# A change to a kernel

A Trainium2 kernel in Tile for eight cores. Each change is traced through the code before it is run; then its result is given, and at the end why.

## The inputs

From the reference program:

~~~python
kernel_name = 'mk_recurrent_d1_jaxref_r8_9c4b99'
~~~

The reference program's inputs, by name, type and shape, before any split over the cores:

~~~text
L0_attn_u: bfloat16 [2, 1024, 512]
L0_attn_Lambda_ri: bfloat16 [64, 2]
L0_attn_p_ri: bfloat16 [64, 2]
L0_attn_q_ri: bfloat16 [64, 2]
L0_attn_Vc_ri: bfloat16 [64, 64, 2]
L0_attn_Ct_ri: bfloat16 [1, 64, 2]
L0_attn_Bp: bfloat16 [64, 1]
L0_attn_D: bfloat16 [1]
L0_attn_log_step: bfloat16 [1]
L0_ffn_w1: bfloat16 [1376, 512]
L0_ffn_w3: bfloat16 [1376, 512]
L0_ffn_w2: bfloat16 [512, 1376]
L0_ffn_lora_A1: bfloat16 [16, 512]
L0_ffn_lora_B1: bfloat16 [1376, 16]
L0_ffn_lora_A3: bfloat16 [16, 512]
L0_ffn_lora_B3: bfloat16 [1376, 16]
L0_ffn_lora_A2: bfloat16 [16, 1376]
L0_ffn_lora_B2: bfloat16 [512, 16]
~~~

## The kernel

This version passes the check below.

~~~python
import contextlib
import math
import ml_dtypes
import numpy as np
import concourse.bass as bass
import concourse.tile as tile
from concourse import mybir
from concourse.libnrt import (
    PhysicalAddress,
    get_dma_mask_from_physical,
    logical_to_physical_core_id,
)
F32 = mybir.dt.float32
BF16 = mybir.dt.bfloat16
ALU = mybir.AluOpType
ACTF = mybir.ActivationFunctionType
AX = mybir.AxisListType
ENG = mybir.EngineType
DIM, HID, R, NST, L = 512, 1376, 16, 64, 512
U32 = mybir.dt.uint32
SEG = 172
NWARM = 9
GROUP = [list(range(8))]
def input_shard_spec():
    return {"L0_attn_u": ("core_a", ("core_b", "hbm"), None)}
NF = L // 8
W_CS, W_CR, W_TW = 2 * NF, 1, 16
def _tables():
    j = np.arange(NF)
    rows = []
    for rk in range(8):
        f = 16 * rk + j % 16
        l = 128 * (j // 16) + f
        c, sn = np.cos(np.pi * l / L), np.sin(np.pi * l / L)
        cr = c[:, None]
        c = np.where(l == L // 2, 0.0, c)
        cs = np.repeat(np.concatenate([c, sn])[None], NST, axis=0)
        u = np.arange(4)[None, ::-1]
        w = np.exp(1j * np.pi * l / L)[:, None] * np.exp(2j * np.pi * l[:, None] * u / L) / L
        wre = np.stack([w.real, -w.imag], axis=-1)
        wim = np.stack([w.imag, w.real], axis=-1)
        tw = np.concatenate([wre, wim], axis=1).reshape(NF, W_TW)
        ph = 2 * np.pi * f[:, None] * np.arange(128)[None, ::-1] / 128
        rows.append(np.concatenate([cs, cr, tw, np.cos(ph), -np.sin(ph)], axis=1))
    return np.ascontiguousarray(np.concatenate(rows, axis=0).astype(np.float32))
def kernel(tc: tile.TileContext, ins: dict, outs: list) -> None:
    nc = tc.nc
    V, S, G, PE = nc.vector, nc.scalar, nc.gpsimd, nc.tensor
    x_d = ins["L0_attn_u"][0]
    out_d = outs[0].rearrange("b t d -> (b t) d")
    w1, w3, w2 = ins["L0_ffn_w1"], ins["L0_ffn_w3"], ins["L0_ffn_w2"]
    eye = np.eye(128)
    tab_d = nc.inline_tensor(_tables(), name="tab_r")
    id_d = nc.inline_tensor(
        np.concatenate([eye, eye[::-1]], axis=1).astype(ml_dtypes.bfloat16), name="tab_id"
    )
    kpad = nc.dram_tensor("kpad", [1, 128 + L], BF16)
    with (
        tc.sbuf_pool(name="keep", bufs=1) as kp,
        tc.sbuf_pool(name="work", bufs=3) as wk,
        tc.psum_pool(name="ph", bufs=2) as ph,
        tc.psum_pool(name="po", bufs=1) as po,
        tc.psum_pool(name="pt", bufs=2) as pt,
    ):
        def dap(t, off, ap):
            v = t[tuple([slice(0, 1)] + [slice(None)] * (len(t.shape) - 1))]
            return bass.AP(tensor=v.tensor, offset=v.offset + off, ap=ap)
        x = kp.tile([128, 2, DIM], BF16, name="x")
        idj = kp.tile([128, 256], BF16, name="idj")
        ident = idj[:, 0:128]
        x1 = [kp.tile([128, 8, 256], BF16, name=f"x1_{t}") for t in range(2)]
        x1.append(kp.tile([128, 4, 256], BF16, name="x1_2"))
        x3 = [kp.tile([128, 8, 256], BF16, name=f"x3_{t}") for t in range(2)]
        x3.append(kp.tile([128, 4, 256], BF16, name="x3_2"))
        xr = kp.tile([128, 4, 256], BF16, name="xr")
        x2 = kp.tile([128, 17, 348], BF16, name="x2")
        aa = kp.tile([128, DIM], BF16, name="aa")
        bs = [kp.tile([32, 4, 2, 4, R], BF16, name=f"bs{i}") for i in range(2)]
        bl = [kp.tile([44, 8, R], BF16, name=f"bl{i}") for i in range(2)]
        bb = kp.tile([32, 5, 4, 2, 2, 32], BF16, name="bb")
        br = kp.tile([64, 8, 2, 2, 32], BF16, name="br")
        b2 = kp.tile([128, 4, R], BF16, name="b2")
        prm = kp.tile([NST, 4, 2], BF16, name="prm")
        vc = kp.tile([NST, NST, 2], BF16, name="vc")
        bp = kp.tile([NST, NST], BF16, name="bp")
        ls = kp.tile([NST, 1], BF16, name="ls")
        dsk = kp.tile([1, 1], BF16, name="dsk")
        tabs = kp.tile([NST, W_CS + W_CR + W_TW + 256], F32, name="tabs")
        kp32 = kp.tile([128, 4], F32, name="kp32")
        kall = kp.tile([128, 8, 4], F32, name="kall")
        def ldw(eng, xt, w, t):
            for n in range(2):
                for a2 in range(2):
                    p = 64 * n + 32 * a2
                    if t < 2:
                        src = dap(w, (2 * t + n) * DIM + 256 * a2,
                                  [[4 * DIM, 32], [SEG * DIM, 8], [1, 256]])
                    else:
                        src = dap(w, (SEG * n + 128) * DIM + 256 * a2,
                                  [[DIM, 32], [2 * SEG * DIM, 4], [1, 256]])
                    eng.dma_start(out=xt[p : p + 32], in_=src)
        def late(i):
            G.dma_start(
                out=bl[i][:], in_=dap(ins[LB[i]], 128 * R, [[R, 44], [SEG * R, 8], [1, R]])
            )
        LB = ("L0_ffn_lora_B1", "L0_ffn_lora_B3")
        mh = kp.tile([128, 1], F32, name="mh")
        zer = kp.tile([128, 1], F32, name="zer")
        wz = kp.tile([128, 512], BF16, name="wz")
        zro = kp.tile([1, 128], BF16, name="zro")
        xn = kp.tile([128, 2, DIM], BF16, name="xn")
        xnT = [kp.tile([128, 4, 256], BF16, name=f"xnT{i}") for i in range(2)]
        xnS = kp.tile([128, 4, 256], BF16, name="xnS")
        low = kp.tile([128, 256], BF16, name="low")
        lowt = kp.tile([128, 256], F32, name="lowt")
        mk2 = kp.tile([128, 2], F32, name="mk2")
        aT = kp.tile([128, 4, 128], BF16, name="aT")
        bT = kp.tile([128, 2, 6, 128], BF16, name="bT")
        gT = kp.tile([128, 6, 2, 256], BF16, name="gT")
        y1 = [kp.tile([128, 4, 4, 32, 2], BF16, name=f"y1_{t}") for t in range(5)]
        y3 = [kp.tile([128, 4, 4, 32, 2], BF16, name=f"y3_{t}") for t in range(5)]
        yr = kp.tile([128, 4, 4, 32, 2], BF16, name="yr")
        y2f = kp.tile([128, 2, 2, 17, 32, 2], BF16, name="y2f")
        y2b = kp.tile([128, 3, 17, 32], BF16, name="y2b")
        b2x = kp.tile([128, 4, 4, 32], BF16, name="b2x")
        b2T = kp.tile([128, DIM], BF16, name="b2T")
        s_sb = kp.tile([128, L], BF16, name="s_sb")
        s_s1 = kp.tile([128, L], BF16, name="s_s1")
        low2 = kp.tile([128, 256], BF16, name="low2")
        opp = po.tile([128, 2, 2, 256], F32, name="opp")
        ops = [opp[:, t].rearrange("p a b -> p (a b)") for t in range(2)]
        pieces = [(0, 0, 256), (0, 256, 512), (1, 0, 256), (1, 256, 512)]
        res = [kp.tile([128, 8, c1 - c0], BF16, name=f"res{i}") for i, (t, c0, c1) in enumerate(pieces)]
        hl = [slice(0, 64), slice(64, 128)]
        sends = [(0, hl[0]), (0, hl[1]), (1, slice(0, 128)), (2, slice(0, 128)), (3, hl[0]), (3, hl[1])]
        shared = [r[:] for r in res]
        stack = contextlib.ExitStack()
        cc = stack.enter_context(
            tc.collective(replica_groups=GROUP, shared_outs=shared + [kall[:]], sems=len(sends) + 1)
        )
        order = tc.manual_schedule()
        order.__enter__()
        nc.sync.dma_start(out=x[:, 0, :], in_=x_d[0:128, :])
        S.dma_start(out=x[:, 1, :], in_=x_d[128:256, :])
        nc.sync.dma_start(out=idj[:], in_=id_d[:, :])
        V.memset(zer[:], 0.0)
        V.memset(wz[:], 0.0)
        V.memset(mh[:], -0.5)
        V.memset(mk2[:], 0.0)
        for i in range(2):
            for n in range(2):
                V.memset(mk2[64 * n + 32 * i : 64 * n + 32 * i + 32, i : i + 1], 2.0)
        V.memset(aa[0:64], 0.0)
        V.memset(bb[:], 0.0)
        SY = nc.sync
        for i, nm in enumerate(("L0_ffn_lora_A1", "L0_ffn_lora_A3")):
            SY.dma_start(out=aa[32 * i : 32 * i + R, :], in_=ins[nm][:, :])
        for i in range(2):
            SY.dma_start(
                out=bs[i][:].rearrange("j a n t r -> j (a n) (t r)"),
                in_=dap(ins[LB[i]], 0, [[4 * R, 32], [SEG * R, 8], [1, 4 * R]]),
            )
        ldw(SY, x1[0], w1, 0)
        ldw(SY, x3[0], w3, 0)
        ldw(SY, x1[1], w1, 1)
        SY.dma_start(out=dsk[:], in_=dap(ins["L0_attn_D"], 0, [[1, 1], [1, 1]]))
        ldw(SY, x3[1], w3, 1)
        def ldp(i, nm):
            G.dma_start(out=prm[:, i, :], in_=dap(ins["L0_attn_" + nm], 0, [[2, NST], [1, 2]]))
        G.dma_start(out=bp[:], in_=dap(ins["L0_attn_Bp"], 0, [[0, NST], [1, NST]]))
        G.dma_start(out=vc[:], in_=ins["L0_attn_Vc_ri"][:, :, :])
        ldp(1, "p_ri")
        ldp(2, "Ct_ri")
        S.activation(out=zro[:], in_=wz[0:1, 0:128], func=ACTF.Silu)
        pid = S.partition_id()
        S.copy(out=aa[64:128], in_=aa[0:64])
        S.copy(out=bT[:, :, 5], in_=wz[:, 0:256].rearrange("p (i c) -> p i c", i=2))
        S.copy(out=x2[:, 0:16, 344:348], in_=wz[:, 0:64].rearrange("p (a d) -> p a d", d=4))
        def ld2(a):
            SY.dma_start(
                out=x2[32 * a : 32 * a + 32, 0:16, 0:344],
                in_=w2[:, 344 * a : 344 * (a + 1)].rearrange("(b j) o -> j b o", j=32),
            )
        ld2(0)
        ldw(SY, x1[2], w1, 2)
        ld2(1)
        ldw(SY, x3[2], w3, 2)
        ld2(2)
        ld2(3)
        def warm(k, n):
            for i in range(k):
                PE.matmul(ops[0][:, 0:n], lhsT=wz[:, 0:128], rhs=wz[:, 0:n], start=True, stop=True)
        warm(8, 512)
        def mk_aT():
            ap = ph.tile([128, 4, 128], BF16, name="hp")
            for k in range(4):
                for n in range(2):
                    PE.transpose(ap[64 * n : 64 * n + 64, k, :], aa[:, 4 * n + k : DIM : 8], ident)
            S.copy(out=aT[:], in_=ap[:])
        def mk_bT():
            tp = opp[:, 0, 0].bitcast(BF16).rearrange("p (g c) -> p g c", g=4)
            for g in range(4):
                for a in range(4):
                    PE.transpose(
                        tp[:, g, 32 * a : 32 * a + 32],
                        bb[:, g, a].rearrange("j n i r -> j (n i r)"), idj[0:32, 0:32],
                    )
            def evac():
                for i in range(2):
                    S.mul(out=bT[:, i, 0:4], in_=tp, mul=mk2[:, i : i + 1])
            return evac
        mk_aT()
        mvs, rss, ves = [], [], []
        for t in range(2):
            mvs.append(wk.tile([128, 2], F32, name="mv"))
            rss.append(wk.tile([128, 1], F32, name="rs"))
            ves.append(wk.tile([128, 1], F32, name="ve"))
        def stats(t):
            st = wk.tile([128, 6], F32, name="st")
            V.bn_stats(out=st[:], in_=x[:, t, :])
            return st
        def rstd(t, st):
            V.bn_aggr(out=mvs[t][:], in_=st[:])
            V.tensor_scalar_add(out=ves[t][:], in0=mvs[t][:, 1:2], scalar1=1e-5)
            G.tensor_tensor(out=rss[t][:], in0=ves[t][:], in1=mh[:], op=ALU.pow)
        def norm(t):
            V.tensor_scalar(
                out=xn[:, t, :], in0=x[:, t, :], scalar1=mvs[t][:, 0:1], scalar2=rss[t][:],
                op0=ALU.subtract, op1=ALU.mult,
            )
        def flip(y, xt):
            V.transpose(
                y[:].rearrange("p q a j e -> p q a (j e)").bitcast(U32),
                xt.bitcast(U32).rearrange("p a (i q) -> p q a i", q=4),
            )
        def fl(y, xs, u):
            flip(y[u], xs[u // 2][:, slice(u % 2, 8, 2) if u < 4 else slice(0, 4), :])
        rstd(0, stats(0))
        ldp(3, "q_ri")
        st1 = stats(1)
        norm(0)
        rstd(1, st1)
        for i in range(2):
            for n in range(2):
                V.tensor_copy(
                    out=bb[:, 0:4, :, n, i, 0:R],
                    in_=bs[i][:].rearrange("j a v (h n) r -> j n (v h) a r", n=2)[:, n],
                )
        norm(1)
        s4 = S4(nc, kp, pt, prm, vc, bp, ls, dsk, tabs, kpad, idj[:, 128:256])
        s4.vb()
        fl(y1, x1, 0)
        ldp(0, "Lambda_ri")
        G.dma_start(out=ls[:], in_=dap(ins["L0_attn_log_step"], 0, [[0, NST], [1, 1]]))
        T2 = [slice(0, 128), slice(128, 256)]
        FT = slice(0, 256)
        tps = []
        for t in range(2):
            for h in range(2):
                pool, nm = (ph, "hp") if t and h else (pt, "tp")
                tp = pool.tile([128, 4, 128], BF16, name=nm)
                tps.append(tp)
                for k in range(4):
                    for n in range(2):
                        PE.transpose(
                            tp[64 * n : 64 * n + 64, k, :], xn[:, t, 4 * h + k : DIM : 8], ident
                        )
            if t == 0:
                for h in range(2):
                    S.copy(out=xnT[h][:, :, T2[t]], in_=tps[2 * t + h][:])
                S.dma_start(out=tabs[:], in_=tab_d[bass.ds(pid * NF, NF), :])
                bTe = mk_bT()
            else:
                S.copy(out=xnT[0][:, :, T2[1]], in_=tps[2][:])
                V.tensor_copy(out=xnT[1][:, :, T2[1]], in_=tps[3][:])
        bTe()
        fl(y3, x3, 0)
        s4.params()
        def mk_bT2():
            tp = pt.tile([128, 128], BF16, name="tp")
            for a in range(4):
                PE.transpose(
                    tp[:, 32 * a : 32 * a + 32],
                    bb[:, 4, a].rearrange("j n i r -> j (n i r)"), idj[0:32, 0:32],
                )
            for i in range(2):
                S.mul(out=bT[:, i, 4], in_=tp[:], mul=mk2[:, i : i + 1])
        def mk_bT3():
            tr = pt.tile([128, 128], BF16, name="tp")
            for m in range(8):
                PE.transpose(
                    tr[:, 16 * m : 16 * m + 12],
                    br[32:44, m].rearrange("j n i r -> j (n i r)"), idj[32:44, 32:44],
                )
            for i in range(2):
                S.mul(
                    out=bT[:, i, 5].rearrange("p (m j) -> p m j", j=16)[:, :, 0:12],
                    in_=tr[:].rearrange("p (m j) -> p m j", j=16)[:, :, 0:12],
                    mul=mk2[:, i : i + 1],
                )
        def mk_low():
            lps = [pt.tile([128, 256], F32, name="tp") for n in range(2)]
            for k in range(4):
                for n in range(2):
                    q = slice(64 * n, 64 * n + 64)
                    PE.matmul(
                        lps[n][:], lhsT=aT[q, k, :], rhs=xnT[n][q, k, :], start=k == 0, stop=k == 3,
                        tile_position=(64 * n, 0),
                    )
            S.copy(out=lowt[:], in_=lps[0][:])
            return lambda: V.tensor_tensor(out=low[:], in0=lps[1][:], in1=lowt[:], op=ALU.add)
        def main(hp, y, i, ts=FT, st=None):
            st = i == 0 if st is None else st
            for k in range(8):
                for n in range(2):
                    q = slice(64 * n, 64 * n + 64)
                    PE.matmul(
                        hp[:, n, i, ts], lhsT=y[q, k // 2, :, :, k % 2].rearrange("p a j -> p (a j)"),
                        rhs=xnT[k // 4][q, k % 4, ts], start=k == 0 and st, stop=False, tile_position=(64 * n, 0),
                        skip_group_check=True,
                    )
        def lora(hp, g, n, i, m, ts):
            p = slice(64 * n, 64 * n + 64)
            PE.matmul(
                hp[:, n, m, ts], lhsT=bT[p, i, 2 * (g % 2) + g // 2 if g < 4 else g, :], rhs=low[p, ts], start=False, stop=True,
                tile_position=(64 * n, 0), skip_group_check=True,
            )
        def acts(hp, u, ts, e):
            sg = wk.tile([128, 2, 256], BF16, name="sg")
            h3 = wk.tile([128, 2, 256], BF16, name="h3")
            if u < 5:
                S.activation(out=sg[:, :, ts], in_=hp[:, :, 0, ts], func=ACTF.Silu)
                S.copy(out=h3[:, :, ts], in_=hp[:, :, 1, ts])
                return lambda: e.tensor_tensor(
                    out=gT[:, u, :, ts], in0=h3[:, :, ts], in1=sg[:, :, ts], op=ALU.mult
                )
            S.activation(out=sg[:, 0, ts], in_=hp[:, 0, 0, ts], func=ACTF.Silu)
            S.copy(out=h3[:, 0, ts], in_=hp[:, 1, 0, ts])
            return lambda: e.tensor_tensor(
                out=gT[:, 5, 0, ts], in0=h3[:, 0, ts], in1=sg[:, 0, ts], op=ALU.mult
            )
        hps = {}
        def loras_mm(u, ts=FT):
            hp = hps[u]
            if u < 5:
                for i in range(2):
                    for n in range(2):
                        lora(hp, u, n, i, i, ts)
            else:
                for n in range(2):
                    lora(hp, u, n, n, 0, ts)
        def loras(u, ts=FT, e=V):
            loras_mm(u, ts)
            return acts(hps[u], u, ts, e)
        def new(u):
            hps[u] = opp if u == 2 else ph.tile([128, 2, 2, 256], F32, name="hp")
        def xns(t):
            tp = pt.tile([128, 4, 128], BF16, name="tp")
            for k in range(4):
                PE.transpose(tp[:, k, :], xn[:, t, 128 * k : 128 * k + 128], ident)
            S.copy(out=xnS[:, :, t * 128 : (t + 1) * 128], in_=tp[:])
        new(0)
        main(hps[0], y1[0], 0, T2[0])
        main(hps[0], y1[0], 0, T2[1], False)
        mlow = mk_low()
        brf = br[:].rearrange("p a b c d -> p (a b c d)")
        for h in range(2):
            S.copy(out=brf[:, 512 * h : 512 * h + 512], in_=wz[0:64, :])
        S.copy(out=x2[:, 16, 0:348], in_=wz[:, 0:348])
        main(hps[0], y3[0], 1)
        fl(y1, x1, 1)
        mlow()
        fl(y3, x3, 1)
        new(1)
        main(hps[1], y1[1], 0)
        loras_mm(0)
        fl(y1, x1, 2)
        s4.skip()
        s4.grid()
        fl(y3, x3, 2)
        m0 = acts(hps[0], 0, FT, G)
        S.copy(out=xr[:].rearrange("p a d -> p (a d)")[:, 0:512], in_=wz[:])
        S.copy(out=xr[:].rearrange("p a d -> p (a d)")[:, 512:1024], in_=wz[:])
        for i, w in enumerate((w1, w3)):
            for a2 in range(2):
                for n in range(2):
                    p = 64 * i + 32 * a2 + 16 * n
                    SY.dma_start(
                        out=xr[p : p + 12],
                        in_=dap(w, (SEG * n + 160) * DIM + 256 * a2,
                                [[DIM, 12], [2 * SEG * DIM, 4], [1, 256]]),
                    )
        main(hps[1], y3[1], 1)
        def w2c(g, n):
            if g < 4:
                return y2f[:, g % 2, g // 2, :, :, n]
            return y2b[:, n if g == 4 else 2]
        chunks = [(g, n) for g in range(5) for n in range(2)] + [(5, 0)]
        fin = [kp.tile([128, c1 - c0], BF16, name=f"fin{i}") for i, (t, c0, c1) in enumerate(pieces)]
        def conv(t):
            spt = pt.tile([128, L], F32, name="tp")
            for m in range(4):
                PE.matmul(
                    spt[:, 128 * m :], lhsT=xnS[:, m, T2[t]],
                    rhs=s4.hrev[:, L - 1 : 128 * m - 1 if m else None : -1],
                    start=m == 0, stop=m == 3, skip_group_check=True,
                )
            return spt
        def down_low(l2):
            for i in range(11):
                g, n = chunks[i]
                q = 32 * (i % 4)
                PE.matmul(
                    l2[q : q + 32, :], lhsT=w2c(g, n)[:, 16, :], rhs=gT[:, g, n],
                    start=i < 4, stop=i > 6, tile_position=(0, q),
                    skip_group_check=True,
                )
        def bank(pc):
            return (hps[6] if pc % 2 else opp)[:, pc // 2, 0]
        def dmain(pc, i0, i1):
            t, c0, c1 = pieces[pc]
            for i in range(i0, i1):
                g, n = chunks[i]
                PE.matmul(
                    bank(pc), lhsT=gT[:, g, n, T2[t]],
                    rhs=w2c(g, n)[:, c0 // 32 : c1 // 32, :], start=i == 0, stop=False,
                )
        def dlow(pc):
            t, c0, c1 = pieces[pc]
            PE.matmul(bank(pc), lhsT=low2[:, T2[t]], rhs=b2T[:, c0:c1], start=False, stop=True)
        def down(pc, sv):
            t, c0, c1 = pieces[pc]
            op = bank(pc)
            sg2 = wk.tile([128, DIM], BF16, name="sg2")
            n = c1 - c0
            S.activation(out=sg2[:, 0:n], in_=op, func=ACTF.Silu)
            pr = wk.tile([128, DIM], BF16, name="pr")
            def tail():
                V.tensor_tensor(
                    out=pr[:, 0:n], in0=sg2[:, 0:n], in1=sv[:, c0:c1], op=ALU.mult
                )
                V.tensor_tensor(out=fin[pc][:], in0=pr[:, 0:n], in1=x[:, t, c0:c1], op=ALU.add)
            return tail
        xf = x2[:].bitcast(U32)
        def flip2(v, k):
            V.transpose(
                y2f[:, v, k].rearrange("p b j e -> p b (j e)").bitcast(U32),
                xf[:, :, 86 * v + k : 86 * v + k + 64 : 2],
            )
        fl(y1, x1, 3)
        m1 = loras(1, e=G)
        s4.kernel_a()
        for i in range(2):
            late(i)
        for a in range(4):
            G.dma_start(
                out=x2[32 * a : 32 * a + R, 16, 0:344],
                in_=ins["L0_ffn_lora_A2"][:, 344 * a : 344 * (a + 1)],
            )
        new(2)
        main(hps[2], y1[2], 0)
        s4.chain()
        fl(y3, x3, 3)
        G.dma_start(out=b2[:], in_=ins["L0_ffn_lora_B2"].rearrange("(p k) r -> p k r", k=4))
        main(hps[2], y3[2], 1)
        m2 = loras(2, e=G)
        fl(y1, x1, 4)
        new(3)
        main(hps[3], y1[3], 0)
        for i in range(2):
            G.tensor_copy(
                out=bb[:, 4, :, :, i, 0:R], in_=bl[i][0:32].rearrange("j (a n) r -> j a n r", n=2)
            )
            G.tensor_copy(out=br[32:44, :, i, i, 0:R], in_=bl[i][32:44])
        G.dma_start(out=kpad[0:1, L : L + 128], in_=zro[:])
        mk_bT2()
        s4.kernel_b(kp32)
        m0()
        cc.remote_dma_broadcast_einops(kall[:], kp32[:], remote_sem=cc.sems[6], repeat="R p f -> S p R f")
        fl(y3, x3, 4)
        m1()
        m2()
        main(hps[3], y3[3], 1)
        m3 = loras(3, e=G)
        mk_bT3()
        xns(0)
        m3()
        G.memset(b2x[:], 0.0)
        G.tensor_scalar(
            out=b2x[:, :, :, 0:R], in0=b2[:].unsqueeze(2).broadcast_to([128, 4, 4, R]),
            scalar1=2.0, scalar2=None, op0=ALU.mult,
        )
        flip2(0, 0)
        flip2(1, 0)
        cc.wait_inc(cc.sems[6], 16, acquire=[kall[:]])
        s4.kernel_c(kall)
        new(4)
        main(hps[4], y1[4], 0)
        xns(1)
        main(hps[4], y3[4], 1)
        m4 = loras(4, e=G)
        m4()
        flip(yr, xr[:])
        new(5)
        main(hps[5], yr, 0)
        m5 = loras(5, e=G)
        dmain(0, 0, 4)
        new(6)
        dmain(1, 0, 4)
        flip2(0, 1)
        flip2(1, 1)
        for n in range(2):
            V.transpose(y2b[:, n], x2[:, :, SEG * n + 128 : SEG * n + 160])
        rem = x2[:, :, 160:176]
        aps = [list(d) for d in rem.ap]
        V.transpose(
            y2b[:, 2].rearrange("p b (n s) -> p b n s", n=2),
            bass.AP(tensor=rem.tensor, offset=rem.offset, ap=aps[:2] + [[SEG, 2]] + aps[2:]),
        )
        m5()
        tp = pt.tile([128, 4, 128], BF16, name="tp")
        for k in range(4):
            PE.transpose(tp[:, k, :], b2x[:, k].rearrange("p c r -> p (c r)"), ident)
        S.copy(out=b2T[:].rearrange("p (f k) -> p k f", k=4), in_=tp[:])
        dmain(0, 4, 11)
        l2 = pt.tile([128, 256], F32, name="tp")
        down_low(l2)
        V.tensor_copy(out=low2[:], in_=l2[:])
        sp0 = conv(0)
        dlow(0)
        tail0 = down(0, sp0)
        dmain(1, 4, 11)
        dlow(1)
        tail0()
        S.copy(out=s_sb[:, 256:512], in_=sp0[:, 256:512])
        down(1, s_sb)()
        sp1 = conv(1)
        S.copy(out=s_s1[:], in_=sp1[:])
        for pc in (2, 3):
            dmain(pc, 0, 11)
            dlow(pc)
            down(pc, s_s1)()
        order.__exit__(None, None, None)
        with stack:
            for arm in tc.SwitchCoreId([ENG.Pool, ENG.SP]):
                rank = arm.logical % 8
                base = arm.logical - rank
                phys = [
                    logical_to_physical_core_id(base + r, arm.node_id_4, trn_type="TRN2")
                    for r in range(8)
                ]
                masks = [get_dma_mask_from_physical(phys[r], phys[0]) for r in range(8)]
                if rank == 0:
                    cc.wait_entry_barrier(synchronizes=shared)
                    ov = out_d.rearrange("(r t p) d -> t p r d", t=2, p=128)
                    n = sum(bin(masks[r]).count("1") for r in range(1, 8))
                    def own(i):
                        t, c0, c1 = pieces[i]
                        nc.sync.dma_start(out=ov[t][:, 0, c0:c1], in_=fin[i][:])
                    own(0)
                    own(1)
                    for k, (i, q) in enumerate(sends):
                        t, c0, c1 = pieces[i]
                        if k in (3, 4):
                            own(i)
                        cc.wait_inc(cc.sems[k], n, acquire=[res[i][q, :, :]])
                        nc.sync.dma_start(out=ov[t][q, 1:8, c0:c1], in_=res[i][q, 1:8, :])
                else:
                    pa = PhysicalAddress.from_phys(phys[0], node_id=arm.node_id_4)
                    for k, (i, q) in enumerate(sends):
                        cc.remote_dma(
                            res[i][q, rank, :], fin[i][q, :], remote_sem=cc.sems[k],
                            pid=pa.pnc, routing_id=pa.rid, dma_engine_mask=masks[rank],
                        )
class S4:
    def __init__(self, nc, kp, pt, prm, vc, bp, ls, dsk, tabs, kpad, anti):
        o = W_CS
        self.__dict__.update(
            nc=nc, kp=kp, pt=pt, prm=prm, vc=vc, bp=bp, ls=ls, dsk=dsk, kpad=kpad, anti=anti,
            cs=tabs[:, 0:o], cr=tabs[:, o : o + W_CR], tw=tabs[:, o + W_CR : o + W_CR + W_TW],
            dft=tabs[:, o + W_CR + W_TW :],
        )
    def vb(self):
        nc, kp = self.nc, self.kp
        T = self.T = kp.tile([NST, 2, 2], F32, name="s4T")
        vb = kp.tile([NST, 2, NST], F32, name="vb")
        nc.vector.tensor_tensor(
            out=vb[:], in0=self.vc[:].rearrange("p m c -> p c m"),
            in1=self.bp[:].unsqueeze(1).broadcast_to([NST, 2, NST]), op=ALU.mult,
        )
        nc.vector.reduce_sum(out=T[:, 0, :], in_=vb[:], axis=AX.X)
    def params(self):
        nc, kp = self.nc, self.kp
        V, G, S = nc.vector, nc.gpsimd, nc.scalar
        one = kp.tile([NST, 1], F32, name="c_e")
        G.memset(one[:], math.e)
        par = self.par = kp.tile([NST, 27], F32, name="par")
        nls = kp.tile([NST, 1], F32, name="nls")
        sig = par[:, 26:27]
        pf = kp.tile([NST, 4, 2], F32, name="pf")
        T = self.T
        Q = kp.tile([NST, 2, 2], F32, name="s4Q")
        G.tensor_copy(out=pf[:, 1:4], in_=self.prm[:, 1:4])
        G.tensor_copy(out=T[:, 1, :], in_=pf[:, 1, :])
        G.tensor_copy(out=Q[:, :, 0], in_=T[:, :, 1])
        G.tensor_scalar(out=Q[:, :, 1], in0=T[:, :, 0], scalar1=-1.0, scalar2=None, op0=ALU.mult)
        pv = par[:, 0:12].rearrange("p (j i c) -> p j i c", j=2, i=3)
        vf = pv[:, :, 0:2, :]
        ma = kp.tile([NST, 2, 2, 2], F32, name="ma")
        mb = kp.tile([NST, 2, 2, 2], F32, name="mb")
        for m, src, c in ((ma, T, 0), (mb, Q, 1)):
            G.tensor_tensor(
                out=m[:], in0=src[:].unsqueeze(1).broadcast_to([NST, 2, 2, 2]),
                in1=pf[:, 2:4, c : c + 1].unsqueeze(3).broadcast_to([NST, 2, 2, 2]), op=ALU.mult,
            )
        G.tensor_tensor(out=vf, in0=ma[:], in1=mb[:], op=ALU.add)
        def neg(o, i):
            G.tensor_scalar(out=o, in0=i, scalar1=-1.0, scalar2=None, op0=ALU.mult)
        neg(pv[:, 0, 2, 0:1], pv[:, 0, 1, 1:2])
        G.tensor_copy(out=pv[:, 0, 2, 1:2], in_=pv[:, 0, 1, 0:1])
        G.tensor_copy(out=pv[:, 1, 2, 0:1], in_=pv[:, 1, 0, 1:2])
        neg(pv[:, 1, 2, 1:2], pv[:, 1, 0, 0:1])
        vff = par[:, 0:12].rearrange("p (a c) -> p a c", c=2)
        vef = par[:, 12:24].rearrange("p (a c) -> p a c", c=2)
        G.tensor_copy(out=vef[:, :, 0], in_=vff[:, :, 1])
        neg(vef[:, :, 1], vff[:, :, 0])
        G.tensor_scalar(out=nls[:], in0=self.ls[:], scalar1=-1.0, scalar2=None, op0=ALU.mult)
        G.tensor_tensor(out=sig, in0=one[:], in1=nls[:], op=ALU.pow)
        G.tensor_scalar(out=sig, in0=sig, scalar1=2.0, scalar2=None, op0=ALU.mult)
        G.tensor_scalar(out=par[:, 24:25], in0=self.prm[:, 0, 0:1], scalar1=-1.0, scalar2=None, op0=ALU.mult)
        G.tensor_copy(out=par[:, 25:26], in_=self.prm[:, 0, 1:2])
    def skip(self):
        G = self.nc.gpsimd
        self.dz = self.kp.tile([1, 4], BF16, name="dz")
        G.memset(self.dz[:], 0.0)
        G.tensor_scalar(out=self.dz[:, 3:4], in0=self.dsk[:], scalar1=0.125, scalar2=None, op0=ALU.mult)
    def grid(self):
        nc, kp, par = self.nc, self.kp, self.par
        V = nc.vector
        C, Sn = self.cs[:, 0:NF], self.cs[:, NF : 2 * NF]
        fe = kp.tile([NST, 2, NF], F32, name="fe")
        sq = kp.tile([NST, 2, NF], F32, name="sq")
        t1 = kp.tile([NST, NF], F32, name="t1")
        d2 = kp.tile([NST, NF], F32, name="d2")
        ge = self.ge = kp.tile([NST, 2, NF], F32, name="ge")
        S = nc.scalar
        S.mul(out=t1[:], in_=C, mul=par[:, 25:26])
        S.mul(out=fe[:, 0], in_=C, mul=par[:, 24:25])
        V.scalar_tensor_tensor(
            out=fe[:, 1], in0=Sn, scalar=par[:, 26:27], in1=t1[:], op0=ALU.mult, op1=ALU.subtract
        )
        V.tensor_tensor(out=sq[:], in0=fe[:], in1=fe[:], op=ALU.mult)
        V.tensor_tensor(out=d2[:], in0=sq[:, 0], in1=sq[:, 1], op=ALU.add)
        V.reciprocal(out=d2[:], in_=d2[:])
        V.tensor_tensor(
            out=ge[:], in0=fe[:], in1=d2[:].unsqueeze(1).broadcast_to([NST, 2, NF]), op=ALU.mult
        )
    def kernel_a(self):
        kkp = self.pt.tile([NF, 12], F32, name="tp")
        for j in range(2):
            self.nc.tensor.matmul(
                kkp[:], lhsT=self.ge[:, j, :], rhs=self.par[:, 12 * j : 12 * j + 12],
                start=j == 0, stop=j == 1,
            )
        self.kkp = kkp
    def chain(self):
        nc, kp, cr = self.nc, self.kp, self.cr
        V = nc.vector
        kk = kp.tile([NF, 1, 6, 2], F32, name="kk")
        V.tensor_copy(out=kk[:].rearrange("p a b c -> p (a b c)"), in_=self.kkp[:])
        def tl(n, shape=(NF, 1, 2)):
            return kp.tile(list(shape), F32, name=n)
        def bc(ap):
            return ap.unsqueeze(2).broadcast_to([NF, 1, 2])
        den, dsq, rm = tl("den"), tl("dsq"), tl("rm", (NF, 1))
        V.tensor_tensor(out=den[:], in0=kk[:, :, 4, :], in1=bc(cr), op=ALU.mult)
        m = tl("mm", (NF, 1, 2, 2, 2))
        for i, k in enumerate((3, 5)):
            V.tensor_tensor(
                out=m[:, :, i], in0=kk[:, :, 1:3, :],
                in1=kk[:, :, k, :].unsqueeze(3).broadcast_to([NF, 1, 2, 2]), op=ALU.mult,
            )
        V.tensor_scalar_add(out=den[:, :, 0], in0=den[:, :, 0], scalar1=1.0)
        p4 = tl("p4", (NF, 1, 2, 2))
        V.tensor_tensor(out=p4[:], in0=m[:, :, :, 0, :], in1=m[:, :, :, 1, :], op=ALU.add)
        V.tensor_tensor(out=dsq[:], in0=den[:], in1=den[:], op=ALU.mult)
        nm = tl("nm", (NF, 1, 2, 2))
        V.tensor_tensor(
            out=nm[:], in0=p4[:], in1=den[:].unsqueeze(3).broadcast_to([NF, 1, 2, 2]), op=ALU.mult
        )
        V.tensor_tensor(out=rm[:], in0=dsq[:, :, 0], in1=dsq[:, :, 1], op=ALU.add)
        A = tl("at")
        V.tensor_tensor(out=A[:], in0=nm[:, :, 0], in1=nm[:, :, 1], op=ALU.add)
        V.reciprocal(out=rm[:], in_=rm[:])
        V.tensor_tensor(out=rm[:], in0=rm[:], in1=cr, op=ALU.mult)
        V.tensor_tensor(out=A[:], in0=A[:], in1=bc(rm[:]), op=ALU.mult)
        V.tensor_tensor(out=A[:], in0=kk[:, :, 0, :], in1=A[:], op=ALU.subtract)
        zp = tl("zp", (NF, 8, 2))
        V.tensor_tensor(
            out=zp[:], in0=self.tw.rearrange("p (a b) -> p a b", a=8),
            in1=A[:, 0, :].unsqueeze(1).broadcast_to([NF, 8, 2]), op=ALU.mult,
        )
        self.z = kp.tile([NF, 8], F32, name="z")
        V.reduce_sum(out=self.z[:], in_=zp[:], axis=AX.X)
    def kernel_b(self, kp32):
        nc, z = self.nc, self.z
        PE = nc.tensor
        kps = self.pt.tile([128, 4], F32, name="tp")
        PE.matmul(kps[:], lhsT=self.dft[:, 0:128], rhs=z[:, 0:4], start=True, stop=False)
        PE.matmul(kps[:], lhsT=self.dft[:, 128:256], rhs=z[:, 4:8], start=False, stop=False)
        PE.matmul(kps[:], lhsT=self.anti[0:1, :], rhs=self.dz[:], start=False, stop=True)
        nc.vector.tensor_copy(out=kp32[:], in_=kps[:])
    def kernel_c(self, kall):
        nc, kp = self.nc, self.kp
        ks = kp.tile([128, 4], F32, name="ks")
        kbf = kp.tile([128, 4], BF16, name="kbf")
        nc.vector.reduce_sum(out=ks[:], in_=kall[:].rearrange("p r u -> p u r"), axis=AX.X)
        nc.vector.tensor_copy(out=kbf[:], in_=ks[:])
        kpad = self.kpad
        nc.sync.dma_start(out=kpad[0, 0:L].rearrange("(p u) -> p u", u=4), in_=kbf[:])
        base = kpad[0:1, :]
        rd = bass.AP(tensor=base.tensor, offset=base.offset, ap=[[1, 128], [1, L]])
        self.hrev = kp.tile([128, L], BF16, name="hrev")
        nc.sync.dma_start(out=self.hrev[:], in_=rd)
~~~

## The check

Each version is built for the chip and then run in the instruction-level simulator with its race detector on. The run must end, and the outputs must be finite and agree with the reference within bounds. A version can fail by a data race, a semaphore race, a deadlock, NaN or inf, wrong values, a read of memory that it has not written, or a refusal by the build. The simulator fills memory that was never written with NaN and refuses most reads of bytes that still belong to an earlier tile. Tile gives a tile its slot at its first write; tiles of one tag take their slots in the order in which the code first writes them, while other ready work may be reordered; a deadlock over slots is found when the kernel is built.

## Change 1, to the kernel above

~~~diff
--- before.py
+++ after.py
@@ -24,7 +24,7 @@
 def input_shard_spec():
     return {"L0_attn_u": ("core_a", ("core_b", "hbm"), None)}
 NF = L // 8
-W_CS, W_CR, W_TW = 2 * NF, 1, 16
+W_CS, W_CR, W_TW = 2 * NF, 1, 8
 def _tables():
     j = np.arange(NF)
     rows = []
@@ -32,16 +32,17 @@
         f = 16 * rk + j % 16
         l = 128 * (j // 16) + f
         c, sn = np.cos(np.pi * l / L), np.sin(np.pi * l / L)
-        cr = c[:, None]
+        cr = np.tile(c[:, None], (2, 1))
         c = np.where(l == L // 2, 0.0, c)
-        cs = np.repeat(np.concatenate([c, sn])[None], NST, axis=0)
+        cs = np.repeat(np.concatenate([c, sn])[None], 128, axis=0)
         u = np.arange(4)[None, ::-1]
         w = np.exp(1j * np.pi * l / L)[:, None] * np.exp(2j * np.pi * l[:, None] * u / L) / L
         wre = np.stack([w.real, -w.imag], axis=-1)
         wim = np.stack([w.imag, w.real], axis=-1)
-        tw = np.concatenate([wre, wim], axis=1).reshape(NF, W_TW)
+        tw = np.concatenate([wre, wim], axis=0).reshape(128, W_TW)
         ph = 2 * np.pi * f[:, None] * np.arange(128)[None, ::-1] / 128
-        rows.append(np.concatenate([cs, cr, tw, np.cos(ph), -np.sin(ph)], axis=1))
+        dft = np.concatenate([np.cos(ph), -np.sin(ph)], axis=0)
+        rows.append(np.concatenate([cs, cr, tw, dft], axis=1))
     return np.ascontiguousarray(np.concatenate(rows, axis=0).astype(np.float32))
 def kernel(tc: tile.TileContext, ins: dict, outs: list) -> None:
     nc = tc.nc
@@ -51,9 +52,7 @@
     w1, w3, w2 = ins["L0_ffn_w1"], ins["L0_ffn_w3"], ins["L0_ffn_w2"]
     eye = np.eye(128)
     tab_d = nc.inline_tensor(_tables(), name="tab_r")
-    id_d = nc.inline_tensor(
-        np.concatenate([eye, eye[::-1]], axis=1).astype(ml_dtypes.bfloat16), name="tab_id"
-    )
+    id_d = nc.inline_tensor(eye.astype(ml_dtypes.bfloat16), name="tab_id")
     kpad = nc.dram_tensor("kpad", [1, 128 + L], BF16)
     with (
         tc.sbuf_pool(name="keep", bufs=1) as kp,
@@ -66,8 +65,8 @@
             v = t[tuple([slice(0, 1)] + [slice(None)] * (len(t.shape) - 1))]
             return bass.AP(tensor=v.tensor, offset=v.offset + off, ap=ap)
         x = kp.tile([128, 2, DIM], BF16, name="x")
-        idj = kp.tile([128, 256], BF16, name="idj")
-        ident = idj[:, 0:128]
+        idj = kp.tile([128, 128], BF16, name="idj")
+        ident = idj[:]
         x1 = [kp.tile([128, 8, 256], BF16, name=f"x1_{t}") for t in range(2)]
         x1.append(kp.tile([128, 4, 256], BF16, name="x1_2"))
         x3 = [kp.tile([128, 8, 256], BF16, name=f"x3_{t}") for t in range(2)]
@@ -84,8 +83,8 @@
         vc = kp.tile([NST, NST, 2], BF16, name="vc")
         bp = kp.tile([NST, NST], BF16, name="bp")
         ls = kp.tile([NST, 1], BF16, name="ls")
-        dsk = kp.tile([1, 1], BF16, name="dsk")
-        tabs = kp.tile([NST, W_CS + W_CR + W_TW + 256], F32, name="tabs")
+        dsk = kp.tile([128, 4], BF16, name="dsk")
+        tabs = kp.tile([128, W_CS + W_CR + W_TW + 128], F32, name="tabs")
         kp32 = kp.tile([128, 4], F32, name="kp32")
         kall = kp.tile([128, 8, 4], F32, name="kall")
         def ldw(eng, xt, w, t):
@@ -150,6 +149,7 @@
         for i in range(2):
             for n in range(2):
                 V.memset(mk2[64 * n + 32 * i : 64 * n + 32 * i + 32, i : i + 1], 2.0)
+        V.memset(dsk[:], 0.0)
         V.memset(aa[0:64], 0.0)
         V.memset(bb[:], 0.0)
         SY = nc.sync
@@ -163,7 +163,7 @@
         ldw(SY, x1[0], w1, 0)
         ldw(SY, x3[0], w3, 0)
         ldw(SY, x1[1], w1, 1)
-        SY.dma_start(out=dsk[:], in_=dap(ins["L0_attn_D"], 0, [[1, 1], [1, 1]]))
+        SY.dma_start(out=dsk[127:128, 3:4], in_=dap(ins["L0_attn_D"], 0, [[1, 1], [1, 1]]))
         ldw(SY, x3[1], w3, 1)
         def ldp(i, nm):
             G.dma_start(out=prm[:, i, :], in_=dap(ins["L0_attn_" + nm], 0, [[2, NST], [1, 2]]))
@@ -247,7 +247,7 @@
                     in_=bs[i][:].rearrange("j a v (h n) r -> j n (v h) a r", n=2)[:, n],
                 )
         norm(1)
-        s4 = S4(nc, kp, pt, prm, vc, bp, ls, dsk, tabs, kpad, idj[:, 128:256])
+        s4 = S4(nc, kp, pt, prm, vc, bp, ls, dsk, tabs, kpad)
         s4.vb()
         fl(y1, x1, 0)
         ldp(0, "Lambda_ri")
@@ -268,7 +268,7 @@
             if t == 0:
                 for h in range(2):
                     S.copy(out=xnT[h][:, :, T2[t]], in_=tps[2 * t + h][:])
-                S.dma_start(out=tabs[:], in_=tab_d[bass.ds(pid * NF, NF), :])
+                S.dma_start(out=tabs[:], in_=tab_d[bass.ds(pid * 128, 128), :])
                 bTe = mk_bT()
             else:
                 S.copy(out=xnT[0][:, :, T2[1]], in_=tps[2][:])
@@ -277,25 +277,23 @@
         fl(y3, x3, 0)
         s4.params()
         def mk_bT2():
-            tp = pt.tile([128, 128], BF16, name="tp")
+            tt = pt.tile([128, 2, 128], BF16, name="tp")
+            tp, tr = tt[:, 0], tt[:, 1]
             for a in range(4):
                 PE.transpose(
                     tp[:, 32 * a : 32 * a + 32],
                     bb[:, 4, a].rearrange("j n i r -> j (n i r)"), idj[0:32, 0:32],
                 )
-            for i in range(2):
-                S.mul(out=bT[:, i, 4], in_=tp[:], mul=mk2[:, i : i + 1])
-        def mk_bT3():
-            tr = pt.tile([128, 128], BF16, name="tp")
             for m in range(8):
                 PE.transpose(
                     tr[:, 16 * m : 16 * m + 12],
                     br[32:44, m].rearrange("j n i r -> j (n i r)"), idj[32:44, 32:44],
                 )
             for i in range(2):
+                S.mul(out=bT[:, i, 4], in_=tp, mul=mk2[:, i : i + 1])
                 S.mul(
                     out=bT[:, i, 5].rearrange("p (m j) -> p m j", j=16)[:, :, 0:12],
-                    in_=tr[:].rearrange("p (m j) -> p m j", j=16)[:, :, 0:12],
+                    in_=tr.rearrange("p (m j) -> p m j", j=16)[:, :, 0:12],
                     mul=mk2[:, i : i + 1],
                 )
         def mk_low():
@@ -375,7 +373,6 @@
         main(hps[1], y1[1], 0)
         loras_mm(0)
         fl(y1, x1, 2)
-        s4.skip()
         s4.grid()
         fl(y3, x3, 2)
         m0 = acts(hps[0], 0, FT, G)
@@ -449,7 +446,6 @@
             )
         fl(y1, x1, 3)
         m1 = loras(1, e=G)
-        s4.kernel_a()
         for i in range(2):
             late(i)
         for a in range(4):
@@ -459,6 +455,7 @@
             )
         new(2)
         main(hps[2], y1[2], 0)
+        s4.kernel_a()
         s4.chain()
         fl(y3, x3, 3)
         G.dma_start(out=b2[:], in_=ins["L0_ffn_lora_B2"].rearrange("(p k) r -> p k r", k=4))
@@ -482,8 +479,8 @@
         m2()
         main(hps[3], y3[3], 1)
         m3 = loras(3, e=G)
-        mk_bT3()
         xns(0)
+        xns(1)
         m3()
         G.memset(b2x[:], 0.0)
         G.tensor_scalar(
@@ -491,45 +488,43 @@
             scalar1=2.0, scalar2=None, op0=ALU.mult,
         )
         flip2(0, 0)
-        flip2(1, 0)
         cc.wait_inc(cc.sems[6], 16, acquire=[kall[:]])
         s4.kernel_c(kall)
+        flip2(1, 0)
         new(4)
         main(hps[4], y1[4], 0)
-        xns(1)
         main(hps[4], y3[4], 1)
         m4 = loras(4, e=G)
         m4()
         flip(yr, xr[:])
         new(5)
         main(hps[5], yr, 0)
-        m5 = loras(5, e=G)
-        dmain(0, 0, 4)
+        m5 = loras(5, e=V)
         new(6)
-        dmain(1, 0, 4)
         flip2(0, 1)
         flip2(1, 1)
+        dmain(0, 0, 8)
         for n in range(2):
             V.transpose(y2b[:, n], x2[:, :, SEG * n + 128 : SEG * n + 160])
+        m5()
         rem = x2[:, :, 160:176]
         aps = [list(d) for d in rem.ap]
         V.transpose(
             y2b[:, 2].rearrange("p b (n s) -> p b n s", n=2),
             bass.AP(tensor=rem.tensor, offset=rem.offset, ap=aps[:2] + [[SEG, 2]] + aps[2:]),
         )
-        m5()
         tp = pt.tile([128, 4, 128], BF16, name="tp")
         for k in range(4):
             PE.transpose(tp[:, k, :], b2x[:, k].rearrange("p c r -> p (c r)"), ident)
         S.copy(out=b2T[:].rearrange("p (f k) -> p k f", k=4), in_=tp[:])
-        dmain(0, 4, 11)
+        dmain(0, 8, 11)
         l2 = pt.tile([128, 256], F32, name="tp")
         down_low(l2)
         V.tensor_copy(out=low2[:], in_=l2[:])
         sp0 = conv(0)
         dlow(0)
         tail0 = down(0, sp0)
-        dmain(1, 4, 11)
+        dmain(1, 0, 11)
         dlow(1)
         tail0()
         S.copy(out=s_sb[:, 256:512], in_=sp0[:, 256:512])
@@ -573,11 +568,11 @@
                             pid=pa.pnc, routing_id=pa.rid, dma_engine_mask=masks[rank],
                         )
 class S4:
-    def __init__(self, nc, kp, pt, prm, vc, bp, ls, dsk, tabs, kpad, anti):
+    def __init__(self, nc, kp, pt, prm, vc, bp, ls, dsk, tabs, kpad):
         o = W_CS
         self.__dict__.update(
-            nc=nc, kp=kp, pt=pt, prm=prm, vc=vc, bp=bp, ls=ls, dsk=dsk, kpad=kpad, anti=anti,
-            cs=tabs[:, 0:o], cr=tabs[:, o : o + W_CR], tw=tabs[:, o + W_CR : o + W_CR + W_TW],
+            nc=nc, kp=kp, pt=pt, prm=prm, vc=vc, bp=bp, ls=ls, dsk=dsk, kpad=kpad,
+            cs=tabs[0:NST, 0:o], cr=tabs[:, o : o + W_CR], tw=tabs[:, o + W_CR : o + W_CR + W_TW],
             dft=tabs[:, o + W_CR + W_TW :],
         )
     def vb(self):
@@ -629,11 +624,6 @@
         G.tensor_scalar(out=sig, in0=sig, scalar1=2.0, scalar2=None, op0=ALU.mult)
         G.tensor_scalar(out=par[:, 24:25], in0=self.prm[:, 0, 0:1], scalar1=-1.0, scalar2=None, op0=ALU.mult)
         G.tensor_copy(out=par[:, 25:26], in_=self.prm[:, 0, 1:2])
-    def skip(self):
-        G = self.nc.gpsimd
-        self.dz = self.kp.tile([1, 4], BF16, name="dz")
-        G.memset(self.dz[:], 0.0)
-        G.tensor_scalar(out=self.dz[:, 3:4], in0=self.dsk[:], scalar1=0.125, scalar2=None, op0=ALU.mult)
     def grid(self):
         nc, kp, par = self.nc, self.kp, self.par
         V = nc.vector
@@ -656,37 +646,37 @@
             out=ge[:], in0=fe[:], in1=d2[:].unsqueeze(1).broadcast_to([NST, 2, NF]), op=ALU.mult
         )
     def kernel_a(self):
-        kkp = self.pt.tile([NF, 12], F32, name="tp")
+        kkp = self.pt.tile([128, 12], F32, name="tp")
         for j in range(2):
             self.nc.tensor.matmul(
-                kkp[:], lhsT=self.ge[:, j, :], rhs=self.par[:, 12 * j : 12 * j + 12],
+                kkp[:], lhsT=self.ge[:, j, :].unsqueeze(1).broadcast_to([NST, 2, NF]), rhs=self.par[:, 12 * j : 12 * j + 12],
                 start=j == 0, stop=j == 1,
             )
         self.kkp = kkp
     def chain(self):
         nc, kp, cr = self.nc, self.kp, self.cr
         V = nc.vector
-        kk = kp.tile([NF, 1, 6, 2], F32, name="kk")
+        kk = kp.tile([128, 1, 6, 2], F32, name="kk")
         V.tensor_copy(out=kk[:].rearrange("p a b c -> p (a b c)"), in_=self.kkp[:])
-        def tl(n, shape=(NF, 1, 2)):
+        def tl(n, shape=(128, 1, 2)):
             return kp.tile(list(shape), F32, name=n)
         def bc(ap):
-            return ap.unsqueeze(2).broadcast_to([NF, 1, 2])
-        den, dsq, rm = tl("den"), tl("dsq"), tl("rm", (NF, 1))
+            return ap.unsqueeze(2).broadcast_to([128, 1, 2])
+        den, dsq, rm = tl("den"), tl("dsq"), tl("rm", (128, 1))
         V.tensor_tensor(out=den[:], in0=kk[:, :, 4, :], in1=bc(cr), op=ALU.mult)
-        m = tl("mm", (NF, 1, 2, 2, 2))
+        m = tl("mm", (128, 1, 2, 2, 2))
         for i, k in enumerate((3, 5)):
             V.tensor_tensor(
                 out=m[:, :, i], in0=kk[:, :, 1:3, :],
-                in1=kk[:, :, k, :].unsqueeze(3).broadcast_to([NF, 1, 2, 2]), op=ALU.mult,
+                in1=kk[:, :, k, :].unsqueeze(3).broadcast_to([128, 1, 2, 2]), op=ALU.mult,
             )
         V.tensor_scalar_add(out=den[:, :, 0], in0=den[:, :, 0], scalar1=1.0)
-        p4 = tl("p4", (NF, 1, 2, 2))
+        p4 = tl("p4", (128, 1, 2, 2))
         V.tensor_tensor(out=p4[:], in0=m[:, :, :, 0, :], in1=m[:, :, :, 1, :], op=ALU.add)
         V.tensor_tensor(out=dsq[:], in0=den[:], in1=den[:], op=ALU.mult)
-        nm = tl("nm", (NF, 1, 2, 2))
+        nm = tl("nm", (128, 1, 2, 2))
         V.tensor_tensor(
-            out=nm[:], in0=p4[:], in1=den[:].unsqueeze(3).broadcast_to([NF, 1, 2, 2]), op=ALU.mult
+            out=nm[:], in0=p4[:], in1=den[:].unsqueeze(3).broadcast_to([128, 1, 2, 2]), op=ALU.mult
         )
         V.tensor_tensor(out=rm[:], in0=dsq[:, :, 0], in1=dsq[:, :, 1], op=ALU.add)
         A = tl("at")
@@ -695,27 +685,24 @@
         V.tensor_tensor(out=rm[:], in0=rm[:], in1=cr, op=ALU.mult)
         V.tensor_tensor(out=A[:], in0=A[:], in1=bc(rm[:]), op=ALU.mult)
         V.tensor_tensor(out=A[:], in0=kk[:, :, 0, :], in1=A[:], op=ALU.subtract)
-        zp = tl("zp", (NF, 8, 2))
+        zp = tl("zp", (128, 4, 2))
         V.tensor_tensor(
-            out=zp[:], in0=self.tw.rearrange("p (a b) -> p a b", a=8),
-            in1=A[:, 0, :].unsqueeze(1).broadcast_to([NF, 8, 2]), op=ALU.mult,
-        )
-        self.z = kp.tile([NF, 8], F32, name="z")
+            out=zp[:], in0=self.tw.rearrange("p (a b) -> p a b", a=4),
+            in1=A[:, 0, :].unsqueeze(1).broadcast_to([128, 4, 2]), op=ALU.mult,
+        )
+        self.z = kp.tile([128, 4], F32, name="z")
         V.reduce_sum(out=self.z[:], in_=zp[:], axis=AX.X)
     def kernel_b(self, kp32):
-        nc, z = self.nc, self.z
-        PE = nc.tensor
+        nc = self.nc
         kps = self.pt.tile([128, 4], F32, name="tp")
-        PE.matmul(kps[:], lhsT=self.dft[:, 0:128], rhs=z[:, 0:4], start=True, stop=False)
-        PE.matmul(kps[:], lhsT=self.dft[:, 128:256], rhs=z[:, 4:8], start=False, stop=False)
-        PE.matmul(kps[:], lhsT=self.anti[0:1, :], rhs=self.dz[:], start=False, stop=True)
+        nc.tensor.matmul(kps[:], lhsT=self.dft, rhs=self.z[:], start=True, stop=True)
         nc.vector.tensor_copy(out=kp32[:], in_=kps[:])
     def kernel_c(self, kall):
         nc, kp = self.nc, self.kp
         ks = kp.tile([128, 4], F32, name="ks")
         kbf = kp.tile([128, 4], BF16, name="kbf")
         nc.vector.reduce_sum(out=ks[:], in_=kall[:].rearrange("p r u -> p u r"), axis=AX.X)
-        nc.vector.tensor_copy(out=kbf[:], in_=ks[:])
+        nc.vector.tensor_tensor(out=kbf[:], in0=ks[:], in1=self.dsk[:], op=ALU.add)
         kpad = self.kpad
         nc.sync.dma_start(out=kpad[0, 0:L].rearrange("(p u) -> p u", u=4), in_=kbf[:])
         base = kpad[0:1, :]
~~~

### Trace

1. The diff, in order.
 - `W_TW` 16 to 8; `_tables` gives 128 rows per rank, with `cr` tiled, `cs` repeated 128 times, `tw` and `dft` stacked on axis 0.
 - `id_d` and `idj` lose the reversed identity.
 - `dsk` becomes `[128, 4]` BF16, `tabs` becomes `[128, 265]`; a `V.memset(dsk[:], 0.0)` is added and the D load goes to `dsk[127:128, 3:4]`.
 - `S4` loses `anti`; the `tabs` load takes rows `pid * 128`.
 - `mk_bT2` and `mk_bT3` merge: one `tp`-tag tile `tt [128, 2, 128]` BF16.
 - `skip()` goes; `kernel_a` moves behind `main(hps[2], y1[2], 0)`; `xns(1)` moves up; `flip2(1, 0)` moves behind `kernel_c`.
 - `m5` goes to VectorE; the `dmain` splits change to 0..8, 8..11 and 0..11.
 - `kernel_a`, `chain`, `kernel_b` use 128 partitions; `kernel_c` adds `dsk`.

2. Tables. Width is 128 + 1 + 8 + 128 = 265, equal to `W_CS + W_CR + W_TW + 128`. `cr` is 64 rows tiled to 128; `wre` and `wim` are `[64, 4, 2]`, stacked to 128 rows and reshaped to 8 columns. `dft` is cos over minus sin, 128 by 128. Eight ranks give 1024 rows; rank 7 reads 896..1023, inside the table. `cs=tabs[0:NST, 0:o]` keeps the 64 partitions that `grid` needs, and every row of `cs` is the same. These agree.

3. Does the spectrum sum survive? Formerly cos times `z[:, 0:4]` plus minus sin times `z[:, 4:8]`, K = 64 twice. Now partition p < 64 holds the wre product and p >= 64 the wim product, against the matching `dft` row, K = 128 once. `kernel_a` uses `self.ge[:, j, :].unsqueeze(1).broadcast_to([NST, 2, NF])`, so output partitions 64..127 repeat 0..63, and `A` is the same in both halves. The values match.
 Is the zero-step stationary operand legal? Its partition dimension is still dim 0 with 64 rows; later dims are element steps, which an operand may carry. It has 128 columns, and the output is `[128, 12]`. Nothing in the printed lines refuses it, though no other `lhsT` in the kernel is shaped so; a small doubt remains about the builder.

4. The D term. Formerly row 0 of the reversed identity put D * 0.125 at partition 127, column 3, on each of eight cores, summed by `reduce_sum`. Now `in1=self.dsk[:]` adds D once at `[127, 3]`, after the sum. Same element and amount. `dsk` is fully zeroed first, then two bytes are loaded; Tile orders the overlapping writes and the read. The FP32 plus BF16 add is elementwise on VectorE with both inputs starting at partition 0. Closed.

5. Moved `kernel_a`. VectorE order: `fl(y1, x1, 2)`, `grid`, `fl(y3, x3, 2)`, `fl(y1, x1, 3)`, `chain`. TensorE order: `main(hps[1], y3[1], 1)`, `loras(1)`, `main(hps[2], y1[2], 0)`, `kernel_a`. Everything TensorE needs up to `kernel_a` lies before `chain` on VectorE, so no cycle forms. The two earlier `tp` tiles, `lps`, are read by `S.copy(out=lowt...)` and `mlow()`, both earlier. Slots are free.

6. `tp` order afterwards: `kkp`, `tt`, `kps`, xns(0), xns(1), b2T's tile, `l2`, `sp0`, `sp1`, two slots. Each has its reader issued before the second-next tile's first write: `tt` by `S.mul`, `kps` by `tensor_copy(out=kp32...)`, the xns tiles by `S.copy`, b2T's tile by `S.copy`, `l2` by `tensor_copy`. `sp0` is read by `tail0()` and `S.copy(out=s_sb...)` before `sp1`; `sp1` takes the slot of `l2`. No slot deadlock.

7. The merged `mk_bT2`, data first. It reads `br[32:44]`, now earlier. The writers `G.tensor_copy(out=br[32:44, :, i, i, 0:R], ...)` stand directly above the call, and `brf` was zeroed long before. `bT[:, i, 5]` is read only by `lora` for u = 5. Only columns 0..11 of each 16 in `tr` are written and only those are read. Data is sound.

8. The merged `mk_bT2`, banks. `tt` is 2 * 128 * 2 = 512 bytes, one slot, one bank: `tp` is bytes 0..255, `tr` bytes 256..511. The four transposes into `tp` take `bb[:, 4, a]`, with partitions 0..31, and `idj[0:32, 0:32]`: K = 32, row tile 0. The eight into `tr` take `br[32:44, m]` and `idj[32:44, 32:44]`: K = 12 starting at partition 32, row tile 32. All write 128 output partitions, so all four quadrants.
 Can a = 3 and m = 0 write at the same time? The Trainium skill (TensorE page) puts the row position at the operands' start partition, and says matmuls in distinct row groups run concurrently, about 4 ns apart. They complete in program order, but that does not stop overlap of their streams.

9. Is that overlap allowed in one bank? The Trainium skill (PSUM page) states that different row tiles may not access the same PSUM bank at once, that software must synchronise them, and that two such writes of one tiling mode into one bank and quadrant raise a collision. Disjoint columns do not help, since the unit is bank × quadrant.
 Does anything put a wait between them? Both writers are TensorE. Tile gives two TensorE instructions queue order only and leaves exactly this row-tile case to the author, asking for a separate PSUM tile per row tile. Between a = 3 and m = 0 no instruction stands on TensorE; the `S.mul` reads come after all twelve. Before the change `tr` was its own `pt` tile, hence another bank or a slot released through a semaphore.

10. Does the rest of the kernel mix row tiles in one bank? `main` and `lora` write `hp[:, n, ...]` from rows 64 * n, and `hp[:, n]` is 512 FP32, one bank per n. `mk_low` gives each n its own `lps[n]`. `mk_bT` uses row tile 0 only. `down_low` has K = 128 and differs only by column tile. So `tt` is the one bank with two disjoint row tiles, and the suspicion stands.

11. The tail. `dmain(0, 0, 8)` needs chunks g = 0..3, thus all four `flip2` calls, all earlier in the text. Chunks 8..10 need `y2b`, `gT[:, 4]` and `gT[:, 5, 0]`, written before `dmain(0, 8, 11)` by the transposes, `m4()` and `m5()`. `m5()` on VectorE waits on ScalarE and `loras(5)`, which need only earlier work, `flip(yr, xr[:])` among it. `bank(1)` starts at i = 0 in `hps[6]`, whose slot came from `hps[4]`, already read. `flip2(1, 0)` behind `kernel_c` waits for `kall`, whose send needs only earlier work. The semaphores and their counts are untouched.

12. Weighing. Arithmetic, slots and the moved reads hold. The fault is step 8: row tiles 0 and 32 writing one bank in neighbouring TensorE instructions with nothing between them, which should be reported as a PSUM bank conflict. The zero-step `lhsT` is a lesser risk of a refusal. What remains open is whether the detector flags two TensorE writes whose columns are disjoint. The forecast is a data race at `mk_bT2`.

Verdict before the run: it fails with a data race (chance of passing: 27 in 100).

### Result

The version was refused by the build.

~~~text
AssertionError: matmul: the stationary operand (lhsT) lowers to [[128, 64], [0, 2], [1, 64]], which must be a [K, M] pattern with exactly one free dimension (got 3 dims including the partition dim); slice or rearrange lhsT so its free dims merge (the compiler back end: "RHS AP can only have one free dimension")
~~~

## Trying a fix

The message names the stationary operand and lowers it to [[128, 64], [0, 2], [1, 64]]. That is `self.ge[:, j, :].unsqueeze(1).broadcast_to([NST, 2, NF])` in `kernel_a`: a partition row of 2 * 64 = 128 elements over 64 partitions, a zero step counted 2, then 64 unit steps. The change introduced this line. Steps 0 and 1 cannot merge into one run of 128 columns, so two free dims remain where one is required. Step 3 left this refusal only as a small doubt. To keep one matmul per `j` and all 128 output partitions, the repair has to supply 128 stored columns, the 64 values twice. `grid` is the place: a `ge` with rows of 2 * NF, filled once per half, keeps one matmul per `j` and all 128 output partitions. The other new operands, `self.dft` and the transposes, have one free dim each, or dims that merge.

~~~diff
--- before.py
+++ after.py
@@ -633,5 +633,5 @@
         t1 = kp.tile([NST, NF], F32, name="t1")
         d2 = kp.tile([NST, NF], F32, name="d2")
-        ge = self.ge = kp.tile([NST, 2, NF], F32, name="ge")
+        ge = self.ge = kp.tile([NST, 2, 2 * NF], F32, name="ge")
         S = nc.scalar
         S.mul(out=t1[:], in_=C, mul=par[:, 25:26])
@@ -643,12 +643,14 @@
         V.tensor_tensor(out=d2[:], in0=sq[:, 0], in1=sq[:, 1], op=ALU.add)
         V.reciprocal(out=d2[:], in_=d2[:])
-        V.tensor_tensor(
-            out=ge[:], in0=fe[:], in1=d2[:].unsqueeze(1).broadcast_to([NST, 2, NF]), op=ALU.mult
-        )
+        for h in range(2):
+            V.tensor_tensor(
+                out=ge[:, :, h * NF : (h + 1) * NF], in0=fe[:],
+                in1=d2[:].unsqueeze(1).broadcast_to([NST, 2, NF]), op=ALU.mult,
+            )
     def kernel_a(self):
         kkp = self.pt.tile([128, 12], F32, name="tp")
         for j in range(2):
             self.nc.tensor.matmul(
-                kkp[:], lhsT=self.ge[:, j, :].unsqueeze(1).broadcast_to([NST, 2, NF]), rhs=self.par[:, 12 * j : 12 * j + 12],
+                kkp[:], lhsT=self.ge[:, j, :], rhs=self.par[:, 12 * j : 12 * j + 12],
                 start=j == 0, stop=j == 1,
             )
~~~

`self.ge[:, j, :]` now lowers to a row step of 256, 64 partitions and one free dim of 128 unit steps. Both halves are written before `kernel_a` reads them, with the same products. The tile grows by 512 bytes per partition, while `tabs` shrinks from 401 to 265 FP32 columns. The refusal hid everything that runs later: the two row tiles in one bank of `tt`, from step 8, are the main remaining risk. Chance of passing: 66 in 100.

The patched version failed with a data race.

~~~text
concourse.bass_interp.WorkerRaceCondition: Worker process crashed during simulation: 1 (exit code 1), 2 (exit code 1), 3 (exit code 1), 4 (exit code 1), 5 (exit code 1), 6 (exit code 1), 7 (exit code 1), 8 (exit code 1)
Worker 1 raised bass_rust.PsumBankConflict: PSUM bank conflict (core 0): PE WRITE(tp_613) and the earlier PE WRITE(tp_613) both use PSUM bank 6, partitions 0-31, and nothing orders them: the earlier instruction is PE instruction #434 and engine PE is only synchronized with PE instructions through #280. PSUM collision: two Tensor Engine matmuls from different row tiles (stationary operands at SBUF partitions 0 and 32, tiling mode 32x128) write the same PSUM bank quadrant (partitions 0-127 and 0-127) without ordering. The PE array runs different row tiles of one tiling mode concurrently; on trn2 [cut]
[cut]
~~~

### A second try, on top of the first

The first fault is gone: the build passed and the simulation ran, and a fault that the refusal had hidden now shows, the one found in steps 8 to 10. The message is cut. Both PE writes name tp_613 and bank 6; operands start at SBUF partitions 0 and 32, mode 32x128. In `mk_bT2` those are the transposes of `bb[:, 4, a]` with `idj[0:32, 0:32]` and of `br[32:44, m]` with `idj[32:44, 32:44]`, joined in one bank by the new `tt`. The earlier write is #434, while PE is synchronized only through #280. The repair can part the row tiles by bank or by a wait. Two `tp` tiles, both alive until the `S.mul` reads, supply two banks and keep the merged function. `main`, `lora` and `mk_low` already use one bank per row tile.

~~~diff
--- before.py
+++ after.py
@@ -278,6 +278,6 @@
         s4.params()
         def mk_bT2():
-            tt = pt.tile([128, 2, 128], BF16, name="tp")
-            tp, tr = tt[:, 0], tt[:, 1]
+            tts = [pt.tile([128, 128], BF16, name="tp") for n in range(2)]
+            tp, tr = tts[0][:], tts[1][:]
             for a in range(4):
                 PE.transpose(
~~~

With two slots in `pt`, both tiles are live at once and lie in different banks, so row tiles 0 and 32 share none. The new slot order is `kkp`, `tp`, `tr`, `kps`, xns(0), xns(1). `tr` waits for the copy out of `kkp` in `chain`, `kps` for the reads of `tp`, and xns(0) for those of `tr`; all stand earlier, so no slot cycle forms. A further hidden fault in the tail or the values remains possible. Chance of passing: 85 in 100.

The patched version passed the check.

The passing run confirms both repairs together. The first was also run alone and met the data race; the second was not run without the first, and nothing was run on a chip. The patch cures both faults: `lhsT` has one free dimension, and the two row tiles write different banks. It gives up the single shared `tt` and one multiply in `grid` becomes two. Another way, which was not run, would keep `tt`: with the `S.mul` reads of `tp` put before the `tr` transposes, those transposes would wait for ScalarE.

## Why change 1 failed

The deciding rule comes from the build's message: a stationary operand must have exactly one free dimension once lowered. Two free dims of several elements each merge only where the outer step equals the inner count times the inner step, here 64 * 1 = 64; the broadcast's outer step of 0 does not meet that. Before the change `kernel_a` passed a plain slice of `ge`.

The second fault rests on the PSUM page of the Trainium skill: different row tiles may not write one bank and quadrant at once, and software has to order them. Tile adds nothing to queue order there. Before the change `tr` was a `pt` tile of its own.

On a chip. The build refuses this version, so no program exists and nothing reaches a chip.

The trace in hindsight. Step 3 asked the right question about the zero-step stationary operand and answered it with the general rule for access patterns, that "later dims are element steps, which an operand may carry". It did not lower the pattern or count its free dims. It noticed that no other `lhsT` is shaped so, yet step 12 ranked the risk as lesser. The kernel gives a hint: `main` flattens its `lhsT` with `rearrange("p a j -> p (a j)")`, while `rhs=w2c(g, n)[:, c0 // 32 : c1 // 32, :]` stays unflattened.

Steps 8 to 10 hold: once the operand built, the detector reported the shared bank of `tt`. That also settles what step 12 left open, since the two writes took disjoint columns and were flagged. The verdict named a real fault, but one that stands behind a refusal by the build. The patched version, with both cured, passed, in line with the trace's findings on the tables, the D term, the slots and the tail.

To carry over. When a change hands a matmul a broadcast or multi-dim `lhsT`, lower it to step and count pairs and check that the free dims merge into one: a zero-step repeat of a run of several elements does not, so within one `lhsT` the copies must be stored. When it merges PSUM tiles, check that all TensorE writers of one tiling mode into one bank and quadrant use one row tile or have a wait or an explicit drain between them.
